# A change to a kernel

A Trainium2 kernel in raw Bass. Each change is traced through the code before it is run; then its result is given, and at the end why.

## The inputs

From the reference program:

~~~python
kernel_name = 'mk_decoder_preln_d1_seqx_r4_e86fe8'
~~~

The reference program's inputs, by name, type and shape:

~~~text
x: float32 [16, 256, 512]
fside_S2_0: float32 [256]
ctx_2048: float32 [16, 256, 512]
L0_attn_w_qkv: float32 [1536, 512]
L0_attn_w_proj: float32 [512, 512]
L0_xattn_k: float32 [32, 512]
L0_ffn_gate_w: float32 [512, 1536]
L0_ffn_up_w: float32 [512, 1536]
L0_ffn_down_w: float32 [1536, 512]
L0_ffn_gate_scale: float32 [1536]
L0_ffn_up_scale: float32 [1536]
L0_ffn_down_scale: float32 [512]
~~~

## The kernel

This version passes the check below. Parts that the changes do not touch are left out, as marked.

~~~python
from contextlib import ExitStack
import concourse.bass as bass
from concourse import mybir
HIGH_ON_ACT, LOW_ON_DVE = (1, 3, 5, 7), (0, 3, 6)
F32 = mybir.dt.float32
F16 = mybir.dt.float16
BF16 = mybir.dt.bfloat16
I32 = mybir.dt.int32
ALU = mybir.AluOpType
ACT = mybir.ActivationFunctionType
AXIS = mybir.AxisListType
P = 128
RMAX = bass.bass_isa.ReduceOp.max
EPS = 1e-5
ROUND = 1.5 * 2.0 ** 23
MASKED = -1e30
FP8_STEP = 1.5 * 2.0 ** 20
FP8_MIN_NORMAL = 2.0 ** -6
class Step:
    def __init__(self, sem):
        self.sem, self.value = sem, 0
class Program:
    def __init__(self, nc, ctx):
        self.nc, self.ctx, self.steps = nc, ctx, {}
        self.queues = {e: [] for e in ("sync", "scalar", "vector", "gpsimd", "tensor")}
    def step(self, name):
        if name not in self.steps:
            self.steps[name] = Step(self.ctx.enter_context(self.nc.semaphore(name)))
        return self.steps[name]
    def put(self, engine, build, after=(), done=None, by=1):
        step = self.step(done) if done else None
        self.queues[engine].append((list(after), build, step, by))
        if step is None:
            return None
        step.value += by
        return (step, step.value)
    def load(self, queue, out, in_, after=(), done=None):
        eng = {"sync": self.nc.sync, "scalar": self.nc.scalar, "gpsimd": self.nc.gpsimd}[queue]
        return self.put(queue, lambda: eng.dma_start(out, in_), after, done, 16)
    def emit(self, block):
        for engine, queue in self.queues.items():
            def run(eng, queue=queue):
                waited = {}
                for after, build, step, by in queue:
# ... lines 45 to 54 left out
                    if step is not None:
                        made.then_inc(step.sem, by)
            {"sync": block.sync, "scalar": block.scalar, "vector": block.vector,
             "gpsimd": block.gpsimd, "tensor": block.tensor}[engine](run)
class Ring:
    def __init__(self, tiles):
        self.tiles, self.free, self.at = tiles, [[] for _ in tiles], 0
    def take(self):
        i = self.at % len(self.tiles)
        self.at += 1
        waits, self.free[i] = self.free[i], []
        return i, self.tiles[i], waits
    def release(self, i, *tokens):
        self.free[i] += [t for t in tokens if t is not None]
def decoder_kernel(nc, x, skip, ctx_in, w_qkv, w_proj, k_turned, w_gate, w_up, w_down,
                   gate_scale, up_scale, down_scale, x1_dram, wq8_dram, out, parts=3):
    V, S, G, T = nc.vector, nc.scalar, nc.gpsimd, nc.tensor
    B, N, C = x.shape
    HEADS, D = 16, C // 16
    CB = C // P
    NT = N // P
    M_HEADS, M_POS = k_turned.shape[0], N // k_turned.shape[0]
    INNER = w_gate.shape[1]
    IB = INNER // P
    SCORE_SCALE = float(D) ** -0.5
    with ExitStack() as ctx:
        prog = Program(nc, ctx)
        put, load = prog.put, prog.load
        def sb(where, name, shape, dt):
            return where.enter_context(nc.sbuf_tensor(name, shape, dt))
        def pb(where, name, shape, dt):
            return where.enter_context(nc.psum_tensor(name, shape, dt))
# ... lines 87 to 91 left out
        PIECE = 512
# ... lines 93 to 117 left out
        z = put("gpsimd", lambda: G.affine_select(
            out=pick[:], in_=pick[:], compare_op=ALU.is_ge, fill=0.0, base=0,
            pattern=[[-3, HEADS], [0, P]], channel_multiplier=1), [z], "const")
        part1_const = put("gpsimd", lambda: G.affine_select(
            out=pick[:], in_=pick[:], compare_op=ALU.is_ge, fill=0.0, base=2,
            pattern=[[3, HEADS], [0, P]], channel_multiplier=-1), [z], "const")
        x_ring = Ring([q(f"x_sb{i}", [P, NT, C], F32) for i in range(6)])
        stats = q("stats", [P, NT, 6], F32)
        small = [q(f"small{i}", [P, 24], F32) for i in range(2)]
        xn = q("xn", [P, NT, C], F32)
        xq = q("xq", [P, NT, C], BF16)
        xqT = Ring([q(f"xqT{i}", [P, CB, N], BF16) for i in range(2)])
        diag = q("diag", [P, NT, P], F32)
        cbc = Ring([q(f"cbc{i}", [P, N], F32) for i in range(2)])
        state = {}
        hold = {"s1": [], "s0": [], "st0": [], "st1": [], "pv": [], "xn": [], "xq": [], "diag": [], "rest": [],
                "mparts": [], "o_sb": [], "oq": [], "oqT": [], "osmall": [], "stats": [], "sm0": [], "sm1": []}
        def normalise(b):
            st = state[b] = {}
            xi, xs, fr = x_ring.take()
            st["x"] = (xi, xs)
            view = x[b].rearrange("(t p) c -> p t c", p=P)
            got = st["x_in"] = load("sync", xs[:], view, fr, f"x_in{xi}")
            yield
            sm = small[b % 2]
            key = f"sm{b % 2}"
            mean, var = sm[:, 0:2 * NT:2], sm[:, 1:2 * NT:2]
            rstd, shift, am, inv, c = (sm[:, 4 + 2 * j:6 + 2 * j] for j in range(5))
            for t in range(NT):
                a = put("vector", lambda t=t: V.bn_stats(stats[:, t, :], xs[:, t, :]), [got] + hold["stats"], "ln")
                a = put("vector", lambda t=t: V.bn_aggr(sm[:, 2 * t:2 * t + 2], stats[:, t, :]), [a] + hold[key], "ln")
            hold["stats"] = [a]
            a = put("vector", lambda: V.tensor_scalar(rstd, var, EPS, None, ALU.add), [a], "ln")
            r = put("gpsimd", lambda: G.tensor_tensor(rstd, rstd, minus_half[:, 0:NT], ALU.pow), [a, const_ready], "rstd")
            yield
            a = put("vector", lambda: V.scalar_tensor_tensor(out=shift, in0=mean, scalar=-1.0, in1=rstd,
                                                             op0=ALU.mult, op1=ALU.mult), [r], "ln")
            for t in range(NT):
                n = put("scalar", lambda t=t: S.activation(
                    xn[:, t, :], xs[:, t, :], ACT.Identity, bias=shift[:, t:t + 1], scale=rstd[:, t:t + 1]),
                    [a] + hold["xn"], "xn")
# ... lines 159 to 171 left out
            for t in range(NT):
                dg = put("gpsimd", lambda t=t: G.tensor_scalar(diag[:, t, :], ident[:], c[:, t:t + 1], 0.0, ALU.mult, ALU.add),
                         [a] + hold["diag"], "diag")
            hold[key] = [n]
            yield
            qz = put("vector", lambda: V.tensor_scalar(xq[:], xn[:], ROUND, None, ALU.subtract), [n] + hold["xq"], "xq")
            hold["xn"] = [qz]
            mi, bank, fr = misc.take()
            for t in range(NT):
                tr = put("tensor", lambda t=t, bank=bank: T.matmul(
                    bank[:, t * P:(t + 1) * P], ones[:], diag[:, t, :], start=True, stop=True),
                    [dg] + fr, "cbc_pe" if t == NT - 1 else None)
            hold["diag"] = [tr]
            ci, cc, fr = cbc.take()
# ... lines 186 to 191 left out
            for cb in range(CB):
                for t in range(NT):
                    last = cb == CB - 1 and t == NT - 1
                    tr = put("tensor", lambda cb=cb, t=t, bb=bb: T.transpose(
                        bb[:, cb, t * P:(t + 1) * P], xq[:, t, cb * P:(cb + 1) * P], ident_b[:]),
                        [qz, const_ready] + fr, "xqT_pe" if last else None)
            hold["xq"] = [tr]
            ti, tt, fr = xqT.take()
            e = put("scalar", lambda tt=tt, bb=bb: S.activation(tt[:], bb, ACT.Copy), [tr] + fr, "xqT")
            misc.release(mi, e)
            st["xqT"] = (ti, tt, e)
            yield
        def drain(gen):
            for _ in gen:
                pass
        WB = 4
        with ExitStack() as prep:
# ... lines 209 to 234 left out
            for i in range(4):
# ... lines 236 to 244 left out
                for ob in range(WB):
# ... lines 246 to 254 left out
                    e = put("scalar", lambda dst=dst, o0=o0, src=src: S.activation(
                        dst[:, :, o0:o0 + P], src, ACT.Copy), [tr], "wT")
                    misc.release(mi, e)
                tern.release(ti, tr)
            weights_ready = e
        qkt = Ring([q(f"qkt{i}", [P, 2, N], F32) for i in range(2)])
        GQ = C // P
        R = P // D
        qkhl = Ring([q(f"qkhl{i}", [P, 2, 2, GQ, N], F16) for i in range(2)])
        packs = Ring([q(f"pack{i}", [P, 2, R, GQ, N], F16) for i in range(3)])
        v32 = Ring([q(f"v32{i}", [P, C], F32) for i in range(2)])
        VW = 2 * D + 1
        vhl = Ring([q(f"vhl{i}", [P, NT, HEADS, VW], F16) for i in range(3)])
        negmax = Ring([q(f"negmax{i}", [P, NT, HEADS], F32) for i in range(2)])
        rest = q("rest", [P, NT, HEADS], F32)
        mparts = q("mparts", [P, NT, P], BF16)
        nmT = Ring([q(f"nmT{i}", [P, N], BF16) for i in range(2)])
        pT = Ring([q(f"pT{i}", [P, 6, P], F32) for i in range(2)])
        pH = Ring([q(f"pH{i}", [P, 6, P], F16) for i in range(2)])
        pL = Ring([q(f"pL{i}", [P, 6, P], F16) for i in range(2)])
        oraw = Ring([q(f"oraw{i}", [P, NT, HEADS, VW], F32) for i in range(2)])
        o_sb = q("o_sb", [P, NT, HEADS, D], F32)
        oq = q("oq", [P, NT, C], BF16)
        oqT = q("oqT", [P, CB, N], BF16)
        osmall = q("osmall", [P, 3 * NT + NT * HEADS], F32)
        attn_banks = part1.enter_context(ExitStack())
        s_n1 = pb(attn_banks, "s_n1", [P, 2, N], F32)
        s_n0 = pb(attn_banks, "s_n0", [P, 512], F32)
        st_diag = pb(attn_banks, "st_diag", [P, 4, P], F32)
        st_off = pb(attn_banks, "st_off", [P, 4, P], F32)
        pv = pb(attn_banks, "pv", [P, 512], F32)
# ... lines 286 to 288 left out
        def project(b):
            st = state[b]
            ti, xT, xT_ready = st["xqT"]
            ci, cc, cc_ready = st["cbc"]
            hi_i, hl, hl_free = qkhl.take()
            pi, pack, pk_free = packs.take()
            st["pack"] = (pi, pack)
            packed = []
            c = st["c"]
            per = GQ // 2
            def multiply(g2):
                mi, bank, fr = misc.take()
                qk, g0 = g2 // per, (g2 % per) * 2
                for g in range(2):
                    o0 = qk * C + (g0 + g) * P
                    for cb in range(CB):
                        mm = put("tensor", lambda g=g, o0=o0, cb=cb: T.matmul(
                            bank[:, g * N:(g + 1) * N], wqkvT[:, cb, o0:o0 + P], xT[:, cb, :],
                            start=cb == 0, stop=cb == CB - 1), [xT_ready, weights_ready] + fr,
                            "qk_pe" if g == 1 and cb == CB - 1 else None)
                return mi, bank, mm
            def scaled(mi, bank, mm):
                ki, kt, fr = qkt.take()
                a = put("vector", lambda: V.tensor_tensor(
                    kt[:], bank[:].rearrange("p (g n) -> p g n", g=2), cc[:].unsqueeze(1).broadcast_to([P, 2, N]),
                    ALU.mult), [mm, cc_ready] + fr, "qk_scaled")
                misc.release(mi, a)
                return ki, kt, a
            def split_pack(g2, ki, kt, a):
                qk, g0 = g2 // per, (g2 % per) * 2
                h = put("scalar", lambda: S.activation(hl[:, 0, qk, g0:g0 + 2, :], kt[:], ACT.Copy),
                        [a] + hl_free, "qk_high")
                lo = put("gpsimd", lambda: G.tensor_tensor(
                    hl[:, 1, qk, g0:g0 + 2, :], kt[:], hl[:, 0, qk, g0:g0 + 2, :], ALU.subtract),
                    [h] + hl_free, "qk_low")
                qkt.release(ki, lo, h)
                if g2 % per == per - 1:
                    for j in range(4):
                        part = j // 2 if qk == 0 else j % 2
                        for r in range(R):
                            got = load("sync", pack[j * D:(j + 1) * D, qk, r, :, :],
                                       hl[r * D:(r + 1) * D, part, qk, :, :],
                                       [h, lo] + pk_free, f"packed{qk}_{pi}")
                    packed.append(got)
            vi, vt, v_free = vhl.take()
            def multiply_v(t):
                mi, bank, fr = misc.take()
                for cb in range(CB):
                    mm = put("tensor", lambda cb=cb: T.matmul(
                        bank[:], xT[:, cb, t * P:(t + 1) * P], wqkvT[:, cb, 2 * C:3 * C],
                        start=cb == 0, stop=cb == CB - 1), [xT_ready] + fr, "v_pe" if cb == CB - 1 else None)
                return mi, bank, mm
            def scaled_v(t, mi, bank, mm):
                wi, vf, fr = v32.take()
                a = put("scalar", lambda: S.activation(vf[:], bank[:], ACT.Copy, scale=c[:, t:t + 1]),
                        [mm, st["c_ready"]] + fr, "v_scaled")
                misc.release(mi, a)
                return wi, vf, a
            def split_v(t, wi, vf, a):
                vf3 = vf[:].rearrange("p (h d) -> p h d", h=HEADS)
                h = put("vector", lambda: V.tensor_copy(vt[:, t, :, 0:D], vf3), [a] + v_free, "v_high")
                lo = put("gpsimd", lambda: G.tensor_tensor(
                    vt[:, t, :, D:2 * D], vf3, vt[:, t, :, 0:D], ALU.subtract), [h] + v_free, "v_low")
                v32.release(wi, lo, h)
                return lo
            m = multiply(0)
            yield
            kt = scaled(*m)
            m = multiply(1)
            yield
            for g2 in range(2, 2 * per + 1):
                split_pack(g2 - 2, *kt)
                kt = scaled(*m)
                m = multiply(g2) if g2 < 2 * per else multiply_v(0)
                yield
            split_pack(2 * per - 1, *kt)
            qkhl.release(hi_i, *packed)
            cbc.release(ci, kt[2])
            st["packed"] = packed
            v0 = scaled_v(0, *m)
            m = multiply_v(1)
            xqT.release(ti, m[2])
            yield
            split_v(0, *v0)
            v1 = scaled_v(1, *m)
            hold[f"sm{b % 2}"].append(v1[2])
            yield
            st["v"] = (vi, vt, split_v(1, *v1))
            yield
        def head_at(h):
            return h % R, h // R
        def row_max(b, p):
            st = state[b]
            pi, pack = st["pack"]
            if p == 0:
                st["negmax"] = negmax.take()
            nm, nm_free = st["negmax"][1], st["negmax"][2]
            for hh in range(2):
                r, g = head_at(2 * p + hh)
                put("tensor", lambda hh=hh, r=r, g=g: T.matmul(
                    s_n1[:, hh, :], pack[:, 0, r, g, P:N], pack[:, 1, r, g, :], start=True, stop=False),
                    st["packed"] + hold["s1"])
                a1 = put("tensor", lambda hh=hh: T.matmul(
                    s_n1[:, hh, P:N], ident_b[:], mask[:], start=False, stop=True), [part1_const],
                    "s_pe" if hh else None)
            for hh in range(2):
                r, g = head_at(2 * p + hh)
                put("tensor", lambda hh=hh, r=r, g=g: T.matmul(
                    s_n0[:, hh * P:(hh + 1) * P], pack[:, 0, r, g, 0:P], pack[:, 1, r, g, 0:P], start=True, stop=False),
                    hold["s0"])
                a0 = put("tensor", lambda hh=hh: T.matmul(
                    s_n0[:, hh * P:(hh + 1) * P], ident_b[:], mask[:], start=False, stop=True), [],
                    "s_pe" if hh else None)
            st[("s", p)] = (a1, a0)
        def take_max(b, p):
            st = state[b]
            nm, nm_free = st["negmax"][1], st["negmax"][2]
            a1, a0 = st[("s", p)]
            m1 = put("vector", lambda: V.tensor_reduce(out=nm[:, 1, 2 * p:2 * p + 2], in_=s_n1[:], op=ALU.max,
                                                       axis=AXIS.X, negate=True), [a1] + nm_free, "max")
            m0 = put("vector", lambda: V.tensor_reduce(
                out=nm[:, 0, 2 * p:2 * p + 2], in_=s_n0[:, 0:2 * P].rearrange("p (h n) -> p h n", h=2), op=ALU.max,
                axis=AXIS.X, negate=True), [a0], "max")
            hold["s1"], hold["s0"] = [m1], [m0]
            st["max_done"] = m0
        def max_rows(b):
            st = state[b]
            ni, nm, _ = st["negmax"]
            cols = mparts[:, :, 0:3 * HEADS].rearrange("p t (h j) -> p t h j", j=3)
            a = put("vector", lambda: V.tensor_copy(cols[:, :, :, 0], nm[:]), [st["max_done"], set_once] + hold["mparts"], "mpart")
            a = put("vector", lambda: V.tensor_tensor(rest[:], nm[:], cols[:, :, :, 0], ALU.subtract), [a], "mpart")
            negmax.release(ni, a)
            a = put("vector", lambda: V.tensor_copy(cols[:, :, :, 1], rest[:]), [a], "mpart")
            a = put("vector", lambda: V.tensor_tensor(cols[:, :, :, 2], rest[:], cols[:, :, :, 1], ALU.subtract), [a], "mpart")
            yield
            mi, bank, fr = misc.take()
            bb = bank[:].bitcast(BF16)
            for t in range(NT):
                tr = put("tensor", lambda t=t, bb=bb: T.transpose(bb[:, t * P:(t + 1) * P], mparts[:, t, :], ident_b[:]),
                         [a] + fr, "mT_pe" if t == NT - 1 else None)
            hold["mparts"] = [tr]
            ni, nt, fr = nmT.take()
            e = put("scalar", lambda nt=nt, bb=bb: S.activation(nt[:], bb[:, 0:N], ACT.Copy), [tr] + fr, "mT")
            misc.release(mi, e)
            st["nmT"] = (ni, nt, e)
            yield
        def probabilities(b, p):
            st = state[b]
            pi, pack = st["pack"]
            ni, nt, nt_ready = st["nmT"]
            def score_block(bank, at, h, key, query, free):
                r, g = head_at(h)
                keys, queries = slice(key * P, (key + 1) * P), slice(query * P, (query + 1) * P)
                put("tensor", lambda: T.matmul(bank[:, at, :], pack[:, 1, r, g, keys], pack[:, 0, r, g, queries],
                                               start=True, stop=False), free)
                return put("tensor", lambda: T.matmul(bank[:, at, :], pick[:, h, :], nt[:, queries],
                                                      start=False, stop=True), [nt_ready], "st_pe")
            for hh in range(2):
                for tile in range(2):
                    a0 = score_block(st_diag, 2 * hh + tile, 2 * p + hh, tile, tile, hold["st0"])
            for hh in range(2):
                a1 = score_block(st_off, hh, 2 * p + hh, 0, 1, hold["st1"])
            ti, pt, fr = pT.take()
            e0 = put("scalar", lambda: S.activation(pt[:, 0:4, :], st_diag[:], ACT.Exp, scale=ws[:, 4:5]),
                     [a0, ws_ready] + fr, "exp")
            e1 = put("scalar", lambda: S.activation(pt[:, 4:6, :], st_off[:, 0:2, :], ACT.Exp, scale=ws[:, 4:5]),
                     [a1], "exp")
            hold["st0"], hold["st1"] = [e0], [e1]
            st[("e", p)] = (ti, pt, e0, e1)
            if p == HEADS // 2 - 1:
                packs.release(pi, a1)
                nmT.release(ni, a1)
        def causal(b, p):
            ti, pt, e0, e1 = state[b][("e", p)]
            m = put("gpsimd", lambda: G.affine_select(
                out=pt[:, 0:4, :], in_=pt[:, 0:4, :], compare_op=ALU.is_ge, fill=0.0, base=0,
                pattern=[[0, 4], [1, P]], channel_multiplier=-1), [e0], "causal")
            state[b][("m", p)] = m
        def split(b, p):
            ti, pt, e0, e1 = state[b][("e", p)]
            m = state[b][("m", p)]
            hi_i, ph, fr_h = pH.take()
            lo_i, pl, fr_l = pL.take()
            if p in HIGH_ON_ACT:
                h = put("scalar", lambda: S.activation(ph[:], pt[:], ACT.Copy), [m, e1] + fr_h, "p_high_act")
            else:
                h = put("vector", lambda: V.tensor_copy(ph[:], pt[:]), [m, e1] + fr_h, "p_high")
            if p in LOW_ON_DVE:
                lo = put("vector", lambda: V.tensor_tensor(pl[:], pt[:], ph[:], ALU.subtract), [h] + fr_l, "p_low_dve")
            else:
                lo = put("gpsimd", lambda: G.tensor_tensor(pl[:], pt[:], ph[:], ALU.subtract), [h] + fr_l, "p_low")
            pT.release(ti, h, lo)
            state[b][("p", p)] = (hi_i, ph, lo_i, pl, h, lo)
        def weigh(b, p):
            st = state[b]
            hi_i, ph, lo_i, pl, h_ready, lo_ready = st[("p", p)]
            vi, vt, v_ready = st["v"]
            if p == 0:
                st["oraw"] = oraw.take()
            ow, ow_free = st["oraw"][1], st["oraw"][2]
            acc = pv[:, 0:NT * 2 * VW].rearrange("p (t h w) -> p t h w", t=NT, h=2)
            first = True
            for t in range(NT):
                for hh in range(2):
                    terms = [(src, mt) for mt in range(t + 1) for src in (ph, pl)]
                    for n, (src, mt) in enumerate(terms):
                        block = 2 * hh + t if mt == t else 4 + hh
                        last = t == NT - 1 and hh == 1 and n == len(terms) - 1
                        mm = put("tensor", lambda t=t, hh=hh, src=src, mt=mt, block=block, n=n, k=len(terms): T.matmul(
                            acc[:, t, hh, :], src[:, block, :], vt[:, mt, 2 * p + hh, :],
                            start=n == 0, stop=n == k - 1),
                            ([h_ready, lo_ready, v_ready] + hold["pv"]) if first else [], "pv_pe" if last else None)
                        first = False
            e = put("scalar", lambda: S.activation(ow[:, :, 2 * p:2 * p + 2, :], acc, ACT.Copy), [mm] + ow_free, "pv_out")
            hold["pv"] = [e]
            pH.release(hi_i, mm)
            pL.release(lo_i, mm)
            if p == HEADS // 2 - 1:
                vhl.release(vi, mm)
                st["weighed"] = e
        def finish(b):
            st = state[b]
            oi, ow, _ = st["oraw"]
            done = st["weighed"]
            xi, xs = st["x"]
            am, inv, c2 = (osmall[:, NT * j:NT * (j + 1)] for j in range(3))
            rl = osmall[:, 3 * NT:3 * NT + NT * HEADS].rearrange("p (t h) -> p t h", t=NT)
            a = put("vector", lambda: V.reciprocal(rl, ow[:, :, :, 2 * D]), [done] + hold["osmall"], "o")
            o = put("gpsimd", lambda: G.tensor_tensor(o_sb[:], ow[:, :, :, 0:D], ow[:, :, :, D:2 * D], ALU.add),
                    [done] + hold["o_sb"], "o_sum")
            oraw.release(oi, a, o)
            yield
            a = put("vector", lambda: V.tensor_tensor(
                o_sb[:], o_sb[:], rl.unsqueeze(3).broadcast_to([P, NT, HEADS, D]), ALU.mult), [a, o], "o")
            flat = o_sb[:].rearrange("p t h d -> p t (h d)")
            a = put("vector", lambda: V.tensor_reduce(out=am, in_=flat, op=ALU.max, axis=AXIS.X,
                                                      apply_absolute_value=True), [a], "o")
            a = put("vector", lambda: V.tensor_scalar(am, am, ws[:, 0:1], EPS, ALU.mult, ALU.max), [a], "o")
            a = put("vector", lambda: V.reciprocal(inv, am), [a], "o")
            a = put("vector", lambda: V.tensor_scalar(inv, inv, 127.0, ws[:, 0:1], ALU.mult, ALU.mult), [a], "o")
            a = put("vector", lambda: V.tensor_scalar(c2, am, 1.0 / 127.0, ws[:, 2:3], ALU.mult, ALU.mult), [a], "o")
            yield
            for t in range(NT):
                n = put("scalar", lambda t=t: S.activation(
                    flat[:, t, :], flat[:, t, :], ACT.Copy, bias=ROUND, scale=inv[:, t:t + 1]), [a], "o_round")
            yield
            qz = put("vector", lambda: V.tensor_scalar(oq[:], flat, ROUND, None, ALU.subtract), [n] + hold["oq"], "oq")
            hold["o_sb"] = [qz]
            yield
            mi, bank, fr = misc.take()
            bb = bank[:].bitcast(BF16).rearrange("p (c n) -> p c n", c=CB)
            for cb in range(CB):
                for t in range(NT):
                    last = cb == CB - 1 and t == NT - 1
                    tr = put("tensor", lambda cb=cb, t=t, bb=bb: T.transpose(
                        bb[:, cb, t * P:(t + 1) * P], oq[:, t, cb * P:(cb + 1) * P], ident_b[:]),
                        [qz] + fr, "oqT_pe" if last else None)
            hold["oq"] = [tr]
            e = put("scalar", lambda bb=bb: S.activation(oqT[:], bb, ACT.Copy), [tr] + hold["oqT"], "oqT")
            misc.release(mi, e)
            yield
            for t in range(NT):
                mi, bank, fr = misc.take()
                for cb in range(CB):
                    mm = put("tensor", lambda t=t, cb=cb, bank=bank: T.matmul(
                        bank[:], oqT[:, cb, t * P:(t + 1) * P], wprojT[:, cb, :],
                        start=cb == 0, stop=cb == CB - 1), [e] + fr, "proj_pe" if cb == CB - 1 else None)
                yield
                a = put("vector", lambda t=t, bank=bank: V.scalar_tensor_tensor(
                    out=xs[:, t, :], in0=bank[:], scalar=c2[:, t:t + 1], in1=xs[:, t, :],
                    op0=ALU.mult, op1=ALU.add), [mm, st["ln_done"], st["x_in"]], "x1")
                misc.release(mi, a)
            hold["oqT"] = [mm]
            hold["osmall"] = [a, n]
            stored = load("sync", x1_dram[b * N:(b + 1) * N, :].rearrange("(t p) c -> p t c", p=P), xs[:], [a],
                          f"x1_out{xi}")
            x_ring.release(xi, stored)
            x1_stored[xi] = stored
            del state[b]
        x1_stored = {}
        fw_raw = Ring([q(f"fw_raw{i}", [P, PIECE], F32) for i in range(2)])
# ... lines 570 to 574 left out
        def ffn_weight_pieces():
            sources = []
            for m, w in ((0, w_gate), (1, w_up)):
                for cb in range(CB):
                    for o in range(INNER // PIECE):
                        sources.append((m, cb * (INNER // PIECE) + o, w[cb * P:(cb + 1) * P, o * PIECE:(o + 1) * PIECE]))
            for ib in range(IB):
                sources.append((2, ib, w_down[ib * P:(ib + 1) * P, :]))
            for m, n, src in sources:
                ri, raw, fr = fw_raw.take()
                got = load("sync", raw[:], src, fr, f"fw_in{ri}")
                yield
                pi, pw, fr = fw_pow.take()
                oi, wo, fo = fw_out.take()
                a = put("vector", lambda raw=raw, pw=pw: V.tensor_scalar(
                    pw[:].bitcast(I32), raw[:].bitcast(I32), 0x7F800000, None, ALU.bitwise_and), [got] + fr, "fw")
                a = put("vector", lambda pw=pw: V.tensor_scalar(pw[:], pw[:], FP8_MIN_NORMAL, FP8_STEP, ALU.max, ALU.mult),
                        [a], "fw")
                a = put("gpsimd", lambda raw=raw, pw=pw: G.tensor_tensor(raw[:], raw[:], pw[:], ALU.add), [a], "fw_add")
                a = put("gpsimd", lambda raw=raw, pw=pw, wo=wo: G.tensor_tensor(wo[:], raw[:], pw[:], ALU.subtract),
                        [a] + fo, "fw_add")
                fw_raw.release(ri, a)
                fw_pow.release(pi, a)
                r = None
                if m < 2:
                    r = put("vector", lambda wo=wo, m=m, n=n: V.tensor_reduce(
                        out=wmax[:, m, n:n + 1], in_=wo[:], op=ALU.max, axis=AXIS.X, apply_absolute_value=True),
                        [a], "fw_max")
                    fw_stored["max"] = r
                stored = load("sync", wq8_dram[m, n], wo[:], [a], f"fw_out{oi}")
                fw_out.release(oi, stored, r)
                fw_stored[oi] = stored
                yield
            yield
        PAIRS = HEADS // 2
        PROB, SPLIT, WEIGH = PAIRS + 2, PAIRS + 3, PAIRS + 4
        NORM_AT, PROJECT_AT = -2 * PAIRS, -PAIRS
        weights = ffn_weight_pieces()
        drain(project(0))
        running = []
        for t in range(PROJECT_AT, B * PAIRS + WEIGH + PAIRS + 2):
            def pair(lag):
                return divmod(t - lag, PAIRS) if 0 <= t - lag < B * PAIRS else None
            b, at = divmod(t - NORM_AT, PAIRS)
            if at == 0 and 2 <= b < B:
                running.append(normalise(b))
            b, at = divmod(t - PROJECT_AT, PAIRS)
            if at == 0 and 1 <= b < B:
                running.append(project(b))
            b, at = divmod(t - WEIGH - PAIRS, PAIRS)
            if at == 0 and 0 <= b < B:
                running.append(finish(b))
            if pair(1):
                take_max(*pair(1))
            if pair(SPLIT):
                split(*pair(SPLIT))
            if pair(PAIRS) and pair(PAIRS)[1] == 0:
                running.append(max_rows(pair(PAIRS)[0]))
            if pair(PROB):
                probabilities(*pair(PROB))
            if pair(WEIGH):
                weigh(*pair(WEIGH))
            running = [gen for gen in running if next(gen, "end") != "end"]
            if t >= PAIRS:
                next(weights, None)
            if pair(0):
                row_max(*pair(0))
            if pair(PROB):
                causal(*pair(PROB))
        assert not running
        drain(weights)
        if parts == 1:
            final += list(x1_stored.values()) + list(fw_stored.values())
# ... lines 648 to 652 left out
        if parts > 1:
            q = lambda *a: sb(ctx, *a)
            misc.tiles.pop(), misc.free.pop()
            GROUP = 4
            MT = B * M_POS
            L = C
            LB = L // P
            HALF = MT * M_POS // 2
            HB = B // 2
# ... lines 662 to 693 left out
            GN = GROUP * P
# ... lines 695 to 819 left out
            def mix(h):
# ... lines 821 to 823 left out
                oi, oT, o_free = oT_ring.take()
                def weigh_sum(yi, y, lb, half, mm):
                    zi, zt, fr = z_ring.take()
                    cols_ = slice(half * HB * M_POS, (half + 1) * HB * M_POS)
# ... lines 828 to 923 left out
            def feed_up(gi):
                gst = groups[gi]
                def fuse(ib, gi_, gb, g_ok, ui, ub, u_ok):
# ... lines 927 to 936 left out
                    return ib, fi, ft, f
                def split(ib, fi, ft, f):
                    h = put("scalar", lambda: S.activation(fuH[:, ib, :], ft[:], ACT.Copy), [f] + hold["fu"], "f_fh")
                    lo = put("gpsimd", lambda: G.tensor_tensor(fuL[:, ib, :], ft[:], fuH[:, ib, :], ALU.subtract),
                             [h] + hold["fu"], "f_fl")
                    fu.release(fi, h, lo)
                    return [h, lo]
# ... lines 944 to 1023 left out
_INS = ["x", "fside_S2_0", "ctx_2048", "L0_attn_w_qkv", "L0_attn_w_proj", "L0_xattn_k", "L0_ffn_gate_w",
        "L0_ffn_up_w", "L0_ffn_down_w", "L0_ffn_gate_scale", "L0_ffn_up_scale", "L0_ffn_down_scale"]
def kernel(**inputs):
# ... lines 1027 to 1031 left out
    for name in _INS:
# ... lines 1033 to 1036 left out
        args.append(nc.dram_tensor(f"in_{name}", a.shape, mybir.dt.from_np(a.dtype), kind="ExternalInput").ap())
    b, n, c = inputs["x"].shape
    inner = inputs["L0_ffn_gate_w"].shape[1]
    x1 = nc.dram_tensor("x1_scratch", (b * n, c), F32, kind="Internal").ap()
    wq8 = nc.dram_tensor("wq8_scratch", (3, c * inner // (P * 512), P, 512), F16, kind="Internal").ap()
    out = nc.dram_tensor("out_y", (b, n, c), F32, kind="ExternalOutput").ap()
# ... lines 1043 to 1046 left out
~~~

## The check

Each version is built for the chip and then run in the instruction-level simulator with its race detector on. The run must end, and the outputs must be finite and agree with the reference within bounds. A version can fail by a data race, a semaphore race, a deadlock, NaN or inf, wrong values, a read of memory that it has not written, or a refusal by the build. The simulator fills memory that was never written with NaN and refuses most reads of bytes that still belong to an earlier tile. The race detector takes semaphore waits and drains, with what follows from them, as order. Queue order serves between TensorE's matmuls and transposes, except in the row-tile case below; on another engine it does not order a compute instruction's write after an earlier compute instruction's read, whatever the distance. It also counts as data races, when nothing orders them, two engines on one PSUM bank and 32-partition quadrant, reads included; two matmuls from different row tiles of one tiling mode into one bank and quadrant; and two Pool instructions in which different Q7 cores both read or both write the same 16 partitions, the cores being counted from each operand's start partition. A wait on an engine's compute instruction covers its earlier compute instructions. Most reads of SBUF or PSUM bytes last written under another tensor's name are refused, padding included.

## Change 1, to the kernel above

~~~diff
--- before.py
+++ after.py
@@ -1,7 +1,6 @@
 from contextlib import ExitStack
 import concourse.bass as bass
 from concourse import mybir
-HIGH_ON_ACT, LOW_ON_DVE = (1, 3, 5, 7), (0, 3, 6)
 F32 = mybir.dt.float32
 F16 = mybir.dt.float16
 BF16 = mybir.dt.bfloat16
@@ -16,6 +15,8 @@
 MASKED = -1e30
 FP8_STEP = 1.5 * 2.0 ** 20
 FP8_MIN_NORMAL = 2.0 ** -6
+LAGS = (1, 2, 3, 4, 5)
+HIGH_ON_ACT, LOW_ON_DVE = (1, 3, 5, 7), (0, 3, 6)
 class Step:
     def __init__(self, sem):
         self.sem, self.value = sem, 0
@@ -59,12 +60,16 @@
 class Ring:
     def __init__(self, tiles):
         self.tiles, self.free, self.at = tiles, [[] for _ in tiles], 0
+        self.taken = set()
     def take(self):
         i = self.at % len(self.tiles)
         self.at += 1
+        assert i not in self.taken, "a tile is released before it is taken again"
+        self.taken.add(i)
         waits, self.free[i] = self.free[i], []
         return i, self.tiles[i], waits
     def release(self, i, *tokens):
+        self.taken.discard(i)
         self.free[i] += [t for t in tokens if t is not None]
 def decoder_kernel(nc, x, skip, ctx_in, w_qkv, w_proj, k_turned, w_gate, w_up, w_down,
                    gate_scale, up_scale, down_scale, x1_dram, wq8_dram, out, parts=3):
@@ -121,9 +126,10 @@
         part1_const = put("gpsimd", lambda: G.affine_select(
             out=pick[:], in_=pick[:], compare_op=ALU.is_ge, fill=0.0, base=2,
             pattern=[[3, HEADS], [0, P]], channel_multiplier=-1), [z], "const")
-        x_ring = Ring([q(f"x_sb{i}", [P, NT, C], F32) for i in range(6)])
+        X_TILES, LOAD_AHEAD = 7, 3
+        x_ring = Ring([q(f"x_sb{i}", [P, NT, C], F32) for i in range(X_TILES)])
         stats = q("stats", [P, NT, 6], F32)
-        small = [q(f"small{i}", [P, 24], F32) for i in range(2)]
+        small = [q(f"small{i}", [P, 24], F32) for i in range(3)]
         xn = q("xn", [P, NT, C], F32)
         xq = q("xq", [P, NT, C], BF16)
         xqT = Ring([q(f"xqT{i}", [P, CB, N], BF16) for i in range(2)])
@@ -131,16 +137,17 @@
         cbc = Ring([q(f"cbc{i}", [P, N], F32) for i in range(2)])
         state = {}
         hold = {"s1": [], "s0": [], "st0": [], "st1": [], "pv": [], "xn": [], "xq": [], "diag": [], "rest": [],
-                "mparts": [], "o_sb": [], "oq": [], "oqT": [], "osmall": [], "stats": [], "sm0": [], "sm1": []}
+                "mparts": [], "o_sb": [], "oq": [], "oqT": [], "osmall0": [], "osmall1": [], "stats": [], "sm0": [], "sm1": [], "sm2": []}
         def normalise(b):
             st = state[b] = {}
             xi, xs, fr = x_ring.take()
             st["x"] = (xi, xs)
             view = x[b].rearrange("(t p) c -> p t c", p=P)
             got = st["x_in"] = load("sync", xs[:], view, fr, f"x_in{xi}")
-            yield
-            sm = small[b % 2]
-            key = f"sm{b % 2}"
+            for _ in range(LOAD_AHEAD):
+                yield
+            sm = small[b % 3]
+            key = f"sm{b % 3}"
             mean, var = sm[:, 0:2 * NT:2], sm[:, 1:2 * NT:2]
             rstd, shift, am, inv, c = (sm[:, 4 + 2 * j:6 + 2 * j] for j in range(5))
             for t in range(NT):
@@ -148,10 +155,12 @@
                 a = put("vector", lambda t=t: V.bn_aggr(sm[:, 2 * t:2 * t + 2], stats[:, t, :]), [a] + hold[key], "ln")
             hold["stats"] = [a]
             a = put("vector", lambda: V.tensor_scalar(rstd, var, EPS, None, ALU.add), [a], "ln")
+            yield
             r = put("gpsimd", lambda: G.tensor_tensor(rstd, rstd, minus_half[:, 0:NT], ALU.pow), [a, const_ready], "rstd")
             yield
             a = put("vector", lambda: V.scalar_tensor_tensor(out=shift, in0=mean, scalar=-1.0, in1=rstd,
                                                              op0=ALU.mult, op1=ALU.mult), [r], "ln")
+            yield
             for t in range(NT):
                 n = put("scalar", lambda t=t: S.activation(
                     xn[:, t, :], xs[:, t, :], ACT.Identity, bias=shift[:, t:t + 1], scale=rstd[:, t:t + 1]),
@@ -176,6 +185,7 @@
             yield
             qz = put("vector", lambda: V.tensor_scalar(xq[:], xn[:], ROUND, None, ALU.subtract), [n] + hold["xq"], "xq")
             hold["xn"] = [qz]
+            yield
             mi, bank, fr = misc.take()
             for t in range(NT):
                 tr = put("tensor", lambda t=t, bank=bank: T.matmul(
@@ -197,6 +207,7 @@
                         [qz, const_ready] + fr, "xqT_pe" if last else None)
             hold["xq"] = [tr]
             ti, tt, fr = xqT.take()
+            yield
             e = put("scalar", lambda tt=tt, bb=bb: S.activation(tt[:], bb, ACT.Copy), [tr] + fr, "xqT")
             misc.release(mi, e)
             st["xqT"] = (ti, tt, e)
@@ -257,7 +268,7 @@
                     misc.release(mi, e)
                 tern.release(ti, tr)
             weights_ready = e
-        qkt = Ring([q(f"qkt{i}", [P, 2, N], F32) for i in range(2)])
+        qkt = Ring([q(f"qkt{i}", [P, 2, N], F32) for i in range(3)])
         GQ = C // P
         R = P // D
         qkhl = Ring([q(f"qkhl{i}", [P, 2, 2, GQ, N], F16) for i in range(2)])
@@ -269,14 +280,14 @@
         rest = q("rest", [P, NT, HEADS], F32)
         mparts = q("mparts", [P, NT, P], BF16)
         nmT = Ring([q(f"nmT{i}", [P, N], BF16) for i in range(2)])
-        pT = Ring([q(f"pT{i}", [P, 6, P], F32) for i in range(2)])
-        pH = Ring([q(f"pH{i}", [P, 6, P], F16) for i in range(2)])
+        pT = Ring([q(f"pT{i}", [P, 6, P], F32) for i in range(3)])
+        pH = Ring([q(f"pH{i}", [P, 6, P], F16) for i in range(3)])
         pL = Ring([q(f"pL{i}", [P, 6, P], F16) for i in range(2)])
         oraw = Ring([q(f"oraw{i}", [P, NT, HEADS, VW], F32) for i in range(2)])
         o_sb = q("o_sb", [P, NT, HEADS, D], F32)
         oq = q("oq", [P, NT, C], BF16)
         oqT = q("oqT", [P, CB, N], BF16)
-        osmall = q("osmall", [P, 3 * NT + NT * HEADS], F32)
+        osmalls = [q(f"osmall{i}", [P, 3 * NT + NT * HEADS], F32) for i in range(2)]
         attn_banks = part1.enter_context(ExitStack())
         s_n1 = pb(attn_banks, "s_n1", [P, 2, N], F32)
         s_n0 = pb(attn_banks, "s_n0", [P, 512], F32)
@@ -291,8 +302,6 @@
             ti, xT, xT_ready = st["xqT"]
             ci, cc, cc_ready = st["cbc"]
             hi_i, hl, hl_free = qkhl.take()
-            pi, pack, pk_free = packs.take()
-            st["pack"] = (pi, pack)
             packed = []
             c = st["c"]
             per = GQ // 2
@@ -314,15 +323,21 @@
                     ALU.mult), [mm, cc_ready] + fr, "qk_scaled")
                 misc.release(mi, a)
                 return ki, kt, a
-            def split_pack(g2, ki, kt, a):
+            def high(g2, ki, kt, a):
                 qk, g0 = g2 // per, (g2 % per) * 2
-                h = put("scalar", lambda: S.activation(hl[:, 0, qk, g0:g0 + 2, :], kt[:], ACT.Copy),
-                        [a] + hl_free, "qk_high")
+                st[("qk", g2)] = put("scalar", lambda: S.activation(hl[:, 0, qk, g0:g0 + 2, :], kt[:], ACT.Copy),
+                                     [a] + hl_free, "qk_high")
+            def low_pack(g2, ki, kt, a):
+                qk, g0 = g2 // per, (g2 % per) * 2
+                h = st.pop(("qk", g2))
                 lo = put("gpsimd", lambda: G.tensor_tensor(
                     hl[:, 1, qk, g0:g0 + 2, :], kt[:], hl[:, 0, qk, g0:g0 + 2, :], ALU.subtract),
                     [h] + hl_free, "qk_low")
                 qkt.release(ki, lo, h)
                 if g2 % per == per - 1:
+                    if qk == 0:
+                        st["pack"] = packs.take()
+                    pi, pack, pk_free = st["pack"]
                     for j in range(4):
                         part = j // 2 if qk == 0 else j % 2
                         for r in range(R):
@@ -330,7 +345,6 @@
                                        hl[r * D:(r + 1) * D, part, qk, :, :],
                                        [h, lo] + pk_free, f"packed{qk}_{pi}")
                     packed.append(got)
-            vi, vt, v_free = vhl.take()
             def multiply_v(t):
                 mi, bank, fr = misc.take()
                 for cb in range(CB):
@@ -345,41 +359,48 @@
                 misc.release(mi, a)
                 return wi, vf, a
             def split_v(t, wi, vf, a):
+                if t == 0:
+                    st["v"] = vhl.take()
+                _, vt, v_free = st["v"]
                 vf3 = vf[:].rearrange("p (h d) -> p h d", h=HEADS)
                 h = put("vector", lambda: V.tensor_copy(vt[:, t, :, 0:D], vf3), [a] + v_free, "v_high")
                 lo = put("gpsimd", lambda: G.tensor_tensor(
                     vt[:, t, :, D:2 * D], vf3, vt[:, t, :, 0:D], ALU.subtract), [h] + v_free, "v_low")
                 v32.release(wi, lo, h)
                 return lo
-            m = multiply(0)
-            yield
-            kt = scaled(*m)
-            m = multiply(1)
-            yield
-            for g2 in range(2, 2 * per + 1):
-                split_pack(g2 - 2, *kt)
-                kt = scaled(*m)
-                m = multiply(g2) if g2 < 2 * per else multiply_v(0)
-                yield
-            split_pack(2 * per - 1, *kt)
+            made, kts = {}, {}
+            for step in range(2 * per + 3):
+                if step >= 3:
+                    low_pack(step - 3, *kts.pop(step - 3))
+                if step >= 2 and step - 2 < 2 * per:
+                    high(step - 2, *kts[step - 2])
+                if step >= 1 and step - 1 < 2 * per:
+                    kts[step - 1] = scaled(*made.pop(step - 1))
+                    last_scaled = kts[step - 1][2]
+                if step < 2 * per:
+                    made[step] = multiply(step)
+                elif step == 2 * per:
+                    m = multiply_v(0)
+                elif step == 2 * per + 1:
+                    v0 = scaled_v(0, *m)
+                    m = multiply_v(1)
+                    xqT.release(ti, m[2])
+                else:
+                    v1 = scaled_v(1, *m)
+                yield
             qkhl.release(hi_i, *packed)
-            cbc.release(ci, kt[2])
+            cbc.release(ci, last_scaled)
             st["packed"] = packed
-            v0 = scaled_v(0, *m)
-            m = multiply_v(1)
-            xqT.release(ti, m[2])
-            yield
+            hold[f"sm{b % 3}"].append(v1[2])
             split_v(0, *v0)
-            v1 = scaled_v(1, *m)
-            hold[f"sm{b % 2}"].append(v1[2])
-            yield
-            st["v"] = (vi, vt, split_v(1, *v1))
+            yield
+            st["v_ready"] = split_v(1, *v1)
             yield
         def head_at(h):
             return h % R, h // R
         def row_max(b, p):
             st = state[b]
-            pi, pack = st["pack"]
+            pi, pack, _ = st["pack"]
             if p == 0:
                 st["negmax"] = negmax.take()
             nm, nm_free = st["negmax"][1], st["negmax"][2]
@@ -434,7 +455,7 @@
             yield
         def probabilities(b, p):
             st = state[b]
-            pi, pack = st["pack"]
+            pi, pack, _ = st["pack"]
             ni, nt, nt_ready = st["nmT"]
             def score_block(bank, at, h, key, query, free):
                 r, g = head_at(h)
@@ -448,31 +469,38 @@
                     a0 = score_block(st_diag, 2 * hh + tile, 2 * p + hh, tile, tile, hold["st0"])
             for hh in range(2):
                 a1 = score_block(st_off, hh, 2 * p + hh, 0, 1, hold["st1"])
+            st[("st", p)] = (a0, a1)
+            if p == HEADS // 2 - 1:
+                packs.release(pi, a1)
+                nmT.release(ni, a1)
+        def exponentials(b, p):
+            a0, a1 = state[b][("st", p)]
             ti, pt, fr = pT.take()
             e0 = put("scalar", lambda: S.activation(pt[:, 0:4, :], st_diag[:], ACT.Exp, scale=ws[:, 4:5]),
                      [a0, ws_ready] + fr, "exp")
             e1 = put("scalar", lambda: S.activation(pt[:, 4:6, :], st_off[:, 0:2, :], ACT.Exp, scale=ws[:, 4:5]),
                      [a1], "exp")
             hold["st0"], hold["st1"] = [e0], [e1]
-            st[("e", p)] = (ti, pt, e0, e1)
-            if p == HEADS // 2 - 1:
-                packs.release(pi, a1)
-                nmT.release(ni, a1)
+            state[b][("e", p)] = (ti, pt, e0, e1)
         def causal(b, p):
             ti, pt, e0, e1 = state[b][("e", p)]
             m = put("gpsimd", lambda: G.affine_select(
                 out=pt[:, 0:4, :], in_=pt[:, 0:4, :], compare_op=ALU.is_ge, fill=0.0, base=0,
                 pattern=[[0, 4], [1, P]], channel_multiplier=-1), [e0], "causal")
             state[b][("m", p)] = m
-        def split(b, p):
+        def high_part(b, p):
             ti, pt, e0, e1 = state[b][("e", p)]
             m = state[b][("m", p)]
             hi_i, ph, fr_h = pH.take()
-            lo_i, pl, fr_l = pL.take()
             if p in HIGH_ON_ACT:
                 h = put("scalar", lambda: S.activation(ph[:], pt[:], ACT.Copy), [m, e1] + fr_h, "p_high_act")
             else:
                 h = put("vector", lambda: V.tensor_copy(ph[:], pt[:]), [m, e1] + fr_h, "p_high")
+            state[b][("h", p)] = (hi_i, ph, h)
+        def low_part(b, p):
+            ti, pt, e0, e1 = state[b][("e", p)]
+            hi_i, ph, h = state[b][("h", p)]
+            lo_i, pl, fr_l = pL.take()
             if p in LOW_ON_DVE:
                 lo = put("vector", lambda: V.tensor_tensor(pl[:], pt[:], ph[:], ALU.subtract), [h] + fr_l, "p_low_dve")
             else:
@@ -482,7 +510,7 @@
         def weigh(b, p):
             st = state[b]
             hi_i, ph, lo_i, pl, h_ready, lo_ready = st[("p", p)]
-            vi, vt, v_ready = st["v"]
+            (vi, vt, _), v_ready = st["v"], st["v_ready"]
             if p == 0:
                 st["oraw"] = oraw.take()
             ow, ow_free = st["oraw"][1], st["oraw"][2]
@@ -499,27 +527,36 @@
                             start=n == 0, stop=n == k - 1),
                             ([h_ready, lo_ready, v_ready] + hold["pv"]) if first else [], "pv_pe" if last else None)
                         first = False
-            e = put("scalar", lambda: S.activation(ow[:, :, 2 * p:2 * p + 2, :], acc, ACT.Copy), [mm] + ow_free, "pv_out")
-            hold["pv"] = [e]
+            st["pv"] = mm
             pH.release(hi_i, mm)
             pL.release(lo_i, mm)
             if p == HEADS // 2 - 1:
                 vhl.release(vi, mm)
-                st["weighed"] = e
+        def weighed(b, p):
+            st = state[b]
+            ow, ow_free = st["oraw"][1], st["oraw"][2]
+            acc = pv[:, 0:NT * 2 * VW].rearrange("p (t h w) -> p t h w", t=NT, h=2)
+            e = put("scalar", lambda: S.activation(ow[:, :, 2 * p:2 * p + 2, :], acc, ACT.Copy),
+                    [st["pv"]] + ow_free, "pv_out")
+            hold["pv"] = [e]
+            st["weighed"] = e
         def finish(b):
             st = state[b]
             oi, ow, _ = st["oraw"]
             done = st["weighed"]
             xi, xs = st["x"]
+            osmall, okey = osmalls[b % 2], f"osmall{b % 2}"
             am, inv, c2 = (osmall[:, NT * j:NT * (j + 1)] for j in range(3))
             rl = osmall[:, 3 * NT:3 * NT + NT * HEADS].rearrange("p (t h) -> p t h", t=NT)
-            a = put("vector", lambda: V.reciprocal(rl, ow[:, :, :, 2 * D]), [done] + hold["osmall"], "o")
-            o = put("gpsimd", lambda: G.tensor_tensor(o_sb[:], ow[:, :, :, 0:D], ow[:, :, :, D:2 * D], ALU.add),
-                    [done] + hold["o_sb"], "o_sum")
+            a = put("vector", lambda: V.reciprocal(rl, ow[:, :, :, 2 * D]), [done] + hold[okey], "o")
+            for t in range(NT):
+                o = put("gpsimd", lambda t=t: G.tensor_tensor(o_sb[:, t], ow[:, t, :, 0:D], ow[:, t, :, D:2 * D], ALU.add),
+                        [done] + hold["o_sb"], "o_sum")
+                yield
             oraw.release(oi, a, o)
-            yield
             a = put("vector", lambda: V.tensor_tensor(
                 o_sb[:], o_sb[:], rl.unsqueeze(3).broadcast_to([P, NT, HEADS, D]), ALU.mult), [a, o], "o")
+            yield
             flat = o_sb[:].rearrange("p t h d -> p t (h d)")
             a = put("vector", lambda: V.tensor_reduce(out=am, in_=flat, op=ALU.max, axis=AXIS.X,
                                                       apply_absolute_value=True), [a], "o")
@@ -544,6 +581,7 @@
                         bb[:, cb, t * P:(t + 1) * P], oq[:, t, cb * P:(cb + 1) * P], ident_b[:]),
                         [qz] + fr, "oqT_pe" if last else None)
             hold["oq"] = [tr]
+            yield
             e = put("scalar", lambda bb=bb: S.activation(oqT[:], bb, ACT.Copy), [tr] + hold["oqT"], "oqT")
             misc.release(mi, e)
             yield
@@ -559,7 +597,7 @@
                     op0=ALU.mult, op1=ALU.add), [mm, st["ln_done"], st["x_in"]], "x1")
                 misc.release(mi, a)
             hold["oqT"] = [mm]
-            hold["osmall"] = [a, n]
+            hold[okey] = [a, n]
             stored = load("sync", x1_dram[b * N:(b + 1) * N, :].rearrange("(t p) c -> p t c", p=P), xs[:], [a],
                           f"x1_out{xi}")
             x_ring.release(xi, stored)
@@ -580,10 +618,13 @@
                         sources.append((m, cb * (INNER // PIECE) + o, w[cb * P:(cb + 1) * P, o * PIECE:(o + 1) * PIECE]))
             for ib in range(IB):
                 sources.append((2, ib, w_down[ib * P:(ib + 1) * P, :]))
-            for m, n, src in sources:
-                ri, raw, fr = fw_raw.take()
-                got = load("sync", raw[:], src, fr, f"fw_in{ri}")
-                yield
+            loaded = []
+            for n_, (m, n, src) in enumerate(sources):
+                while len(loaded) < len(sources) and len(loaded) <= n_ + 1:
+                    ri, raw, fr = fw_raw.take()
+                    loaded.append((ri, raw, load("sync", raw[:], sources[len(loaded)][2], fr, f"fw_in{ri}")))
+                yield
+                ri, raw, got = loaded[n_]
                 pi, pw, fr = fw_pow.take()
                 oi, wo, fo = fw_out.take()
                 a = put("vector", lambda raw=raw, pw=pw: V.tensor_scalar(
@@ -607,40 +648,40 @@
                 yield
             yield
         PAIRS = HEADS // 2
-        PROB, SPLIT, WEIGH = PAIRS + 2, PAIRS + 3, PAIRS + 4
-        NORM_AT, PROJECT_AT = -2 * PAIRS, -PAIRS
+        PROB = PAIRS + 2
+        EXP, HIGH, LOW, WEIGH, WEIGHED = (PROB + i for i in LAGS)
+        FINISH = WEIGHED + PAIRS
+        NORM_AT, PROJECT_AT = -2 * PAIRS - 4 - LOAD_AHEAD, -PAIRS - 2
         weights = ffn_weight_pieces()
-        drain(project(0))
         running = []
-        for t in range(PROJECT_AT, B * PAIRS + WEIGH + PAIRS + 2):
-            def pair(lag):
-                return divmod(t - lag, PAIRS) if 0 <= t - lag < B * PAIRS else None
+        for t in range(PROJECT_AT, B * PAIRS + FINISH + PAIRS + 4):
+            def stage(work, lag):
+                if 0 <= t - lag < B * PAIRS:
+                    work(*divmod(t - lag, PAIRS))
             b, at = divmod(t - NORM_AT, PAIRS)
             if at == 0 and 2 <= b < B:
                 running.append(normalise(b))
             b, at = divmod(t - PROJECT_AT, PAIRS)
-            if at == 0 and 1 <= b < B:
+            if at == 0 and 0 <= b < B:
                 running.append(project(b))
-            b, at = divmod(t - WEIGH - PAIRS, PAIRS)
+            b, at = divmod(t - FINISH, PAIRS)
             if at == 0 and 0 <= b < B:
                 running.append(finish(b))
-            if pair(1):
-                take_max(*pair(1))
-            if pair(SPLIT):
-                split(*pair(SPLIT))
-            if pair(PAIRS) and pair(PAIRS)[1] == 0:
-                running.append(max_rows(pair(PAIRS)[0]))
-            if pair(PROB):
-                probabilities(*pair(PROB))
-            if pair(WEIGH):
-                weigh(*pair(WEIGH))
+            b, at = divmod(t - PAIRS, PAIRS)
+            if at == 0 and 0 <= b < B:
+                running.append(max_rows(b))
+            stage(take_max, 1)
+            stage(exponentials, EXP)
+            stage(low_part, LOW)
+            stage(causal, EXP)
+            stage(weighed, WEIGHED)
+            stage(high_part, HIGH)
+            stage(weigh, WEIGH)
+            stage(row_max, 0)
             running = [gen for gen in running if next(gen, "end") != "end"]
             if t >= PAIRS:
                 next(weights, None)
-            if pair(0):
-                row_max(*pair(0))
-            if pair(PROB):
-                causal(*pair(PROB))
+            stage(probabilities, PROB)
         assert not running
         drain(weights)
         if parts == 1:
~~~

### Trace

1. The hunks, in order.
 - `LAGS` is added and `HIGH_ON_ACT, LOW_ON_DVE` move.
 - `Ring` gains `taken`, with an assert in `take`.
 - `x_ring` goes from 6 to 7 tiles and `small` from 2 to 3, with new hold keys `sm2`, `osmall0` and `osmall1`.
 - `normalise` gains yields (`LOAD_AHEAD`, after the variance, after `shift`, after `qz`, before the `xqT` copy).
 - `qkt`, `pT` and `pH` go to 3 tiles, and `osmall` becomes two.
 - `project` splits into `high` and `low_pack`, and takes `packs` and `vhl` later.
 - `probabilities` loses `exponentials`, `split` becomes `high_part` and `low_part`, and `weigh` loses `weighed`.
 - `finish` gains yields and does `o_sum` per tile.
 - `ffn_weight_pieces` loads one piece ahead.
 - The main loop is reordered.

2. Constants. The shape of `x` and the lines `HEADS, D = 16, C // 16` and `NT = N // P` give NT=2, N=256, C=512, D=32, HEADS=16. So PAIRS=8, PROB=10, EXP=11, HIGH=12, LOW=13, WEIGH=14, WEIGHED=15, FINISH=23, NORM_AT=-23, PROJECT_AT=-10, per=2.

3. Can the instructions deadlock? Each wait is a token returned by an earlier `put`, and every queue keeps the global put order. The order is therefore topological, and no cycle arises.

4. Attention stages, pair p. `exponentials` at tick t precedes `probabilities`, which is last in the tick. So `hold["st0"]` holds e0 of pair p-1 when pair p writes `st_diag`. `weighed` of p precedes `weigh` of p+1 in the same tick, so `hold["pv"] = [e]` guards `pv`. `take_max` of p-1 precedes `row_max` of p, which guards `s_n1` and `s_n0`. `causal` follows `exponentials` in one tick; `high_part` a tick later reads `m`; `low_part` a tick later reads `h`; `weigh` a tick later reads both. Each key exists when read.

5. Pair rings. `pT` is taken at +1 and released at +3; the fourth take comes three ticks after the first, whose release came after two. `pH` is taken at +2 and released at +4, with three tiles. `pL` is taken at +3 and released at +4, with two tiles. All are released in time, with `h`, `lo` or `mm` as waits.

6. Project, starting at 8b-10. Steps 0 to 3 multiply, steps 1 to 4 scale, steps 2 to 5 run `high`, steps 3 to 6 run `low_pack`. The fourth `qkt` take is at step 4; its tile was released at step 3. The packs take is at step 4, tick 8b-6; b+3 takes at 8b+18, and `probabilities(b,7)` released at 8b+17. The `vhl` take is at 8b-3; b+3 takes at 8b+21, the tick of `weigh(b,7)`. Is the release first? `stage(weigh, WEIGH)` precedes `running = [...]`, so yes. `st["packed"]` is set at 8b-3, before `row_max(b,0)` at 8b. `st["pack"]` now has three members and every reader unpacks three.

7. `small` with three tiles. `hold[f"sm{b % 3}"].append(v1[2])` happens at 8b-3; the next `bn_aggr` on that tile is at 8(b+3)-20 = 8b+4, after it. Is the Pool read of `c` into `diag` covered? v1 waits on a matmul queued behind the `diag` matmuls, which waited on `dg`. The later PE token covers them, so it is.

8. `finish`, starting at 8b+23. The yields number 2+1+1+1+1+1+1+2 = 10, so the eleventh call, tick 8b+33, stores and releases `x_ring`. `normalise(b+7)` takes at 8(b+7)-23 = 8b+33, the same tick. Which runs first? `finish(b)` was appended ten ticks earlier and stands ahead in `running`. The release comes first, and the load waits on `stored`. `oraw` is released at 8b+25 and taken by b+2 at 8b+30. `osmalls[b % 2]` returns after 16 ticks, while its hold is set after 10. The last finish ends at 8B+25, inside the range bound 8B+35. `weighed(b,7)` is at 8b+22, before `finish`.

9. Two `o_sum` instructions on Pool write `o_sb[:, t]`, distinct columns, all starting at partition 0, so each Q7 core stays on its own 16 partitions. `oraw.release(oi, a, o)` uses the last `o`, which covers the first.

10. `misc`, the ring that the assert threatens most. Five attention banks of 2 KiB leave three of eight PSUM banks (the Trainium skill's PSUM page gives eight), so at most three tiles; the ring's own line is left out, and three is taken. Modulo 8, project takes at ticks 6, 7, 0, 1, 2, 3, each released a tick later. `finish` takes at 5 (released 6), 7 (released 0), 0 (released 1). `max_rows` takes and releases at 1. `normalise` takes its transpose bank at tick 1+k and releases at 2+k, where k is the number of yields in the omitted part. The cbc bank is taken just before, its release being in unseen lines.

11. Testing step 10 by order of takes, where each needs the third earlier one released. Without `normalise` the order is Fa, P0, Fb, P1, Fc, P2, P3, X, V0, V1. P1 needs Fa (released), Fc needs P0 (released at 7), P2 needs Fb (released earlier in tick 0), V0 needs P2 and V1 needs P3 (released). With k=2 and no yield between them, the two `normalise` takes M1, M2 fall at tick 3 before V1: M1 needs P3 (released at 2), M2 needs X, V1 needs V0 (released just before). With k=0, 3 or 4 it holds too. With k=1 and no yield between the two takes, M2 at tick 2 would need P3, which the younger project releases later in that tick; the assert would stop the build. The printed lines do not give k. This stays open as a risk and is not a finding.

12. Other `normalise` holds. `xqT` is ready at 8b-14+k and project starts at 8b-10, so k up to 4 is safe. `cbc` and `xqT` for b+2 are taken at 8b+1 or later, after their releases at 8b-3 and 8b-5.

13. `ffn_weight_pieces`. Trip 0 loads pieces 0 and 1, and piece 0 is then released. Trip 1 loads piece 2 into tile 0 with that token as wait. The last trip loads nothing because of `len(loaded) < len(sources)`. Lambdas bind `raw=raw`, so the preload does not change them.

14. Lambdas run late. `split_v`, `high`, `low_pack`, `exponentials`, `weighed` each bind their tiles in their own call frame, and the looped ones use `t=t`. No tile is rebound.

15. Space. Growth is 4096 (x) + 96 (small) + 2048 (qkt) + 3072 (pT) + 1536 (pH) + 152 (osmall) = 11000 bytes a partition. The visible tiles, with guesses for the omitted ones, come near 207000 of the 212992 usable bytes that the Trainium skill's SBUF page implies. The exact total cannot be formed.

16. Weighing. No printed line leaves an access unordered. The riskiest new access is the `x_ring` retake in tick 8b+33, closed by `x_ring.release(xi, stored)` running first in `running`. The remaining risks are the assert on `misc`, which turns on unseen yields, and space; both would be build refusals. The forecast is a pass.

Verdict before the run: it passes the check (chance of passing: 79 in 100).

### Result

The version passed the check.

## Why change 1 passed

A near version failed with a data race:

~~~text
RaceCondition: Single-core race (core 0)
WRITE(pack0) without proper synchronization with prior op READ(pack0) which is PE instruction #546, but this WRITE is only synchronized with PE instructions through #545. The current op is SDMA packets on HWDGE queue of SP (qSPDynamicHW) engines 0,1,2,3,4,5,6,7,8,9,10,11,12,13,14,15 (#117 on engine 0).
Prior Instruction I-11406 :  PE Matmult wait:S[exp]>=14 out=[dt.float32@st_off_set:[[512, 128], [1, 128]]] in=[dt.float16@pack0_set+2944:[[8192, 128], [1, 128]], dt.float16@pack0_set+6912:[[8192, 128], [1, 128]]] start_tensor_calc=True stop_tensor_calc=False tile_size=(128, 128) tile_position=(0, 0) 
[cut]
~~~

From that version to this one (the hunks that bear on the fault; 14 others are left out):

~~~diff
--- before.py
+++ after.py
@@ -61,10 +61,14 @@
     def __init__(self, tiles):
         self.tiles, self.free, self.at = tiles, [[] for _ in tiles], 0
+        self.taken = set()
     def take(self):
         i = self.at % len(self.tiles)
         self.at += 1
+        assert i not in self.taken, "a tile is released before it is taken again"
+        self.taken.add(i)
         waits, self.free[i] = self.free[i], []
         return i, self.tiles[i], waits
     def release(self, i, *tokens):
+        self.taken.discard(i)
         self.free[i] += [t for t in tokens if t is not None]
 def decoder_kernel(nc, x, skip, ctx_in, w_qkv, w_proj, k_turned, w_gate, w_up, w_down,
@@ -298,6 +303,4 @@
             ci, cc, cc_ready = st["cbc"]
             hi_i, hl, hl_free = qkhl.take()
-            pi, pack, pk_free = packs.take()
-            st["pack"] = (pi, pack)
             packed = []
             c = st["c"]
@@ -333,4 +336,7 @@
                 qkt.release(ki, lo, h)
                 if g2 % per == per - 1:
+                    if qk == 0:
+                        st["pack"] = packs.take()
+                    pi, pack, pk_free = st["pack"]
                     for j in range(4):
                         part = j // 2 if qk == 0 else j % 2
~~~

The easiest place to break was the `pack` ring. `project(b+3)` reuses the tile of b. `probabilities(b,7)` releases it at tick 8b+17 with `packs.release(pi, a1)`. The passing version runs `st["pack"] = packs.take()` inside `low_pack`, at project's fifth step, tick 8b+18, so `pk_free` carries `a1`.

The near version took the tile at project's start, tick 8b+14 if its main loop, which is not printed, keeps the passing version's schedule. For b 0, `take` then handed over an empty `free` list, and the DMAs waited for `[h, lo]` only. The message fits. The matmul reads `pack0` into `st_off` with `wait:S[exp]>=14`, seven pairs of two, so likely b 0, pair 7. The write is likely project 3's. `lo` follows `causal`, which waits for `e0` and so likely covers the `st_diag` matmuls (through #545), but nothing covers `st_off` (#546).

The kernel before the change also took early (8b+16). There the pair 7 exponentials were queued on ScalarE at 8b+17, before `qk_high` at 8b+19, so `h` covered `a1`. Two moves together removed that cover: exponentials went one tick later to EXP, 8b+18, and project started two ticks earlier, which put `qk_high` at 8b+17, ahead of them.

The deciding rule is the check's: semaphore waits, with what follows from them, order accesses. The new assert would have stopped the near version's early take (not run).

On a chip. No chip run of this version is shown, and a pass in the simulator leaves that open.

The trace in hindsight. The forecast was right. Step 6 decided it: packs retaken at 8b+18, released at 8b+17. Step 16 ranked the `x_ring` retake as riskiest, while the near run broke on `pack`, which step 6 had closed. The trace did not note that the old early take had been covered through `h` and `lo`, by what stood ahead of them in their queues (for `lo`, also the `p_low` of pair 7 at 8b+18). Steps 10 to 12 rested on left-out lines of `normalise` and a guess of three `misc` tiles; step 15's 207000 was a guess too. The pass settles the doubts about assert and space: the build accepted both. It does not give k.

To carry over. When a software pipeline is re-timed, compare the tick of each ring's `take` with the tick of the matching `release`, since a take that runs first does not collect that release's waits. Check also whether a moved instruction had been supplying the missing order through its queue.
